# A change to a kernel

A Trainium2 kernel in raw Bass for eight cores. Each change is traced through the code before it is run; then its result is given, and at the end why.

## The inputs

From the reference program:

~~~python
kernel_name = 'mk_recurrent_d1_jaxref_r8_26de62'
~~~

The reference program's inputs, by name, type and shape, before any split over the cores:

~~~text
L0_attn_hidden_states: float32 [2, 1024, 512]
L0_attn_up_w: float32 [128, 512]
L0_attn_gate_w: float32 [128, 512]
L0_attn_local_point: float32 [128]
L0_attn_local_approx_output: float32 [512, 128]
L0_attn_fuse_weight: float32 [512, 128, 6]
L0_attn_discount_factor: float32 [6]
L0_attn_ffn_gate_w: float32 [1248, 512]
L0_attn_ffn_up_w: float32 [1248, 512]
L0_attn_ffn_down_w: float32 [512, 1248]
L0_ffn_gate_t: int32 [1792, 512]
L0_ffn_up_t: int32 [1792, 512]
L0_ffn_down_t: int32 [512, 1792]
L0_ffn_gate_s: float32 [1792]
L0_ffn_up_s: float32 [1792]
L0_ffn_down_s: float32 [512]
~~~

## The kernel

This version passes the check below.

~~~python
import math
from contextlib import ExitStack
import concourse.bass as bass
from concourse import mybir
P = 128
F32 = mybir.dt.float32
F32R = mybir.dt.float32r
F16 = mybir.dt.float16
I32 = mybir.dt.int32
ALU = mybir.AluOpType
ACT = mybir.ActivationFunctionType
CORES = 8
ALL_ROWS = 2048
ROWS = ALL_ROWS // CORES
RT = ROWS // P
H = 512
KT = H // P
S = 128
G = 6
FA, FB = 1792, 1248
JA = FA // P
JB = (FB + P - 1) // P
CW = KT * P
CHUNK = 3 * CW
GATE, UP, DOWN = PARTS = tuple(slice(i * CW, (i + 1) * CW) for i in range(3))
ORDER = "BBBABAABAABAABABAABAAAAB"
UNITS = len(ORDER)
NTH = [ORDER[:u].count(ORDER[u]) for u in range(UNITS)]
UNIT_A = [u for u in range(UNITS) if ORDER[u] == "A"]
UNIT_B = [u for u in range(UNITS) if ORDER[u] == "B"]
assert len(UNIT_A) == JA and len(UNIT_B) == JB
RAW = 6
INTS = 4
WD = 4
WB = 4
HB = 3
WARM = 23
SPLIT = 3
assert ORDER[:SPLIT] == "B" * SPLIT
TERM_AFTER = {u: n // 2 for n, u in enumerate(UNIT_A) if n % 2 == 0}
FUSE_AFTER = {u: n // 2 for n, u in enumerate(UNIT_A) if n % 2 == 1}
PROJECTION, DISTANCE = slice(0, CW), slice(CW, 2 * CW)
PROJECTION_HALVES = (slice(0, CW // 2), slice(CW // 2, CW))
DISTANCE_HALVES = (slice(CW, CW + CW // 2), slice(CW + CW // 2, 2 * CW))
LOCAL_PARTS = DISTANCE_HALVES + (PROJECTION,)
XS = 2.0 ** 11
HALF = H // 2
EPS = 1e-5
KEEP = 2.5
RESULTS = ((0, slice(0, H)), (1, slice(0, HALF)), (1, slice(HALF, H)))
WIDE = 4
GSC, USC, LP, DISC = 0, JA, 2 * JA, 2 * JA + 1
VEC = 2 * JA + 1 + G
def build(nc, x, wA, wB, wlocal, wfuse, vec, dscale, out):
    with ExitStack() as ctx:
        def sb(name, shape, dt):
            return ctx.enter_context(nc.sbuf_tensor(name, shape, dt))
        def psum(name):
            return ctx.enter_context(nc.psum_tensor(name, [P, 512], F32))
        def sem(name):
            return ctx.enter_context(nc.semaphore(name))
        xrow = sb("xrow", [P, RT, H], F32)
        xn = sb("xn", [P, RT, H], F32)
        res = xn
        xhi = sb("xhi", [P, KT, ROWS], F32R)
        xlo = sb("xlo", [P, KT, ROWS], F32R)
        xhi16 = sb("xhi16", [P, KT, ROWS], F16)
        xlo16 = sb("xlo16", [P, KT, ROWS], F16)
        bn = sb("bn", [P, RT, 6], F32)
        mv = sb("mv", [P, RT, 2], F32)
        negm = sb("negm", [P, 1], F32)
        rstd = sb("rstd", [P, RT], F32)
        eps = sb("eps", [P, 1], F32)
        unused = sb("unused", [P, 2], F32)
        ident = sb("ident", [P, P], F32)
        idle = sb("idle", [P, ROWS], F16)
        raw = sb("raw", [P, RAW, CHUNK], F32)
        wint = sb("wint", [P, INTS, 2 * CW], F16)
        wdown = sb("wdown", [P, WD, CW], F32R)
        whi = sb("whi", [P, WB, CHUNK], F32R)
        wlo = sb("wlo", [P, WB, CHUNK], F32R)
        lraw = sb("lraw", [P, 2 * CW], F32)
        lhi = sb("lhi", [P, 2 * CW], F32R)
        llo = sb("llo", [P, 2 * CW], F32R)
        fraw = sb("fraw", [P, G + 1, H], F32)
        fuse_flat = fraw[:, :, :].rearrange("p m h -> p (m h)")
        fhi = sb("fhi", [P, G + 1, H], F32R)
        flo = sb("flo", [P, G + 1, H], F32R)
        vecs = sb("vecs", [P, VEC], F32)
        em = sb("em", [P, G], F32)
        euler = sb("euler", [P, G], F32)
        minus = sb("minus", [P, G], F32)
        dsb = sb("dsb", [P, H], F32)
        sg = sb("sg", [P, 2, ROWS], F32)
        h32 = sb("h32", [P, 2, ROWS], F32)
        hhi = sb("hhi", [P, HB, ROWS], F32R)
        hlo = sb("hlo", [P, HB, ROWS], F32R)
        up = sb("up", [P, 2, ROWS], F32)
        delta = sb("delta", [P, ROWS], F32)
        near = sb("near", [P, ROWS], F32)
        thi = sb("thi", [P, G + 1, ROWS], F32R)
        tlo = sb("tlo", [P, G + 1, ROWS], F32R)
        g = lraw[:, :].rearrange("p (i h) -> p i h", i=RT)
        late = sb("late", [P, H], F32)
        pair = [(psum(f"gate{i}"), psum(f"up{i}")) for i in range(2)]
        turned = ctx.enter_context(nc.psum_tensor("turned", [P, KT, 512], F32))
        acc_a = [turned[:, i, :] for i in range(RT)]
        acc_b = [turned[:, RT + i, :] for i in range(RT)]
        last_banks = [bank[:, 0:HALF] for bank in pair[1]]
        s_x = [sem(f"s_x{i}") for i in range(RT)]
        s_vec = sem("s_vec")
        s_ds = sem("s_ds")
        s_local = [sem(f"s_local{i}") for i in range(3)]
        s_fuse = [sem(f"s_fuse{n}") for n in range(G // 2 + 1)]
        s_part = [[sem(f"s_part{u}_{p}") for p in range(3)] for u in range(SPLIT)]
        s_raw = [sem(f"s_raw{i}") for i in range(RAW)]
        s_out = [sem(f"s_out{i}") for i in range(RT + 1)]
        s_eps = sem("s_eps")
        s_idle = sem("s_idle")
        s_xhi16 = sem("s_xhi16")
        s_xlo16 = sem("s_xlo16")
        s_scales = sem("s_scales")
        s_zero = sem("s_zero")
        s_id = sem("s_id")
        s_bn = sem("s_bn")
        s_ag = sem("s_ag")
        s_sd = sem("s_sd")
        s_neg = sem("s_neg")
        s_rs = sem("s_rs")
        s_xn_pool = sem("s_xn_pool")
        s_xn_dve = sem("s_xn_dve")
        s_T = sem("s_T")
        s_xhi_act = sem("s_xhi_act")
        s_xhi_dve = sem("s_xhi_dve")
        s_xlo = sem("s_xlo")
        s_dhi = sem("s_dhi")
        s_dlo = sem("s_dlo")
        s_phi = sem("s_phi")
        s_plo = sem("s_plo")
        s_em = sem("s_em")
        s_pow = sem("s_pow")
        s_fhi = sem("s_fhi")
        s_flo = sem("s_flo")
        s_int = sem("s_int")
        s_wdown = sem("s_wdown")
        s_whi = [sem(f"s_whi{p}") for p in range(3)]
        s_wlo = [sem(f"s_wlo{p}") for p in range(3)]
        s_gate = sem("s_gate")
        s_up = sem("s_up")
        s_silu = sem("s_silu")
        s_free = sem("s_free")
        s_hhi = sem("s_hhi")
        s_hlo = sem("s_hlo")
        s_down = sem("s_down")
        s_dve = sem("s_dve")
        s_term = sem("s_term")
        s_ascaled = sem("s_ascaled")
        s_g = sem("s_g")
        s_s = sem("s_s")
        s_res = sem("s_res")
        block = ctx.enter_context(nc.Block())
        def banks(u):
            return pair[(u + 1) % 2]
        def landed(u, part):
            if u < SPLIT:
                return s_part[u][part], 16
            return s_raw[u % RAW], 16 * (u // RAW + (u % RAW >= SPLIT))
        def both(n):
            return slice(2 * n, 2 * n + 2)
        @block.sync
        def _(sp):
            def source(u):
                n = NTH[u]
                return (wA if ORDER[u] == "A" else wB)[:, n * CHUNK:(n + 1) * CHUNK]
            def target(u):
                to = raw[:, u % RAW, :]
                return to.bitcast(I32) if ORDER[u] == "A" else to
            for i in range(RT):
                sp.dma_start(xrow[:, i, :], x[i * P:(i + 1) * P, :]).then_inc(s_x[i], 16)
            for n, part in enumerate(LOCAL_PARTS):
                sp.dma_start(lraw[:, part], wlocal[:, part]).then_inc(s_local[n], 16)
            def third(u, p):
                sp.dma_start(target(u)[:, PARTS[p]], source(u)[:, PARTS[p]]).then_inc(s_part[u][p], 16)
            sp.wait_ge(s_x[0], 16)
            third(0, 0)
            third(0, 1)
            sp.dma_start(vecs[:, :], vec).then_inc(s_vec, 16)
            for u in (1, 2):
                third(u, 0)
                third(u, 1)
            third(0, 2)
            sp.dma_start(target(SPLIT), source(SPLIT)).then_inc(s_raw[SPLIT % RAW], 16)
            third(1, 2)
            third(2, 2)
            for u in range(SPLIT + 1, UNITS):
                before = u - RAW
                if before >= 0:
                    if ORDER[before] == "A":
                        sp.wait_ge(s_int, NTH[before] + 1)
                        sp.wait_ge(s_wdown, NTH[before] + 1)
                    else:
                        for p in range(3):
                            sp.wait_ge(s_wlo[p], NTH[before] + 1)
                sp.dma_start(target(u), source(u)).then_inc(s_raw[u % RAW], 16)
                if u in FUSE_AFTER and FUSE_AFTER[u] % 2 == 0:
                    m = FUSE_AFTER[u]
                    pieces = slice(m * H, min(m + 2, G + 1) * H)
                    sp.dma_start(fuse_flat[:, pieces], wfuse[:, pieces]).then_inc(s_fuse[m // 2], 16)
            sp.dma_start(dsb[:, :], dscale).then_inc(s_ds, 16)
            for n, (i, cols) in enumerate(RESULTS):
                sp.wait_ge(s_res, n + 1)
                sp.dma_start(out[i * P:(i + 1) * P, cols], res[:, i, cols]).then_inc(s_out[n], 16)
            for n in range(len(RESULTS)):
                sp.wait_ge(s_out[n], 16)
        @block.gpsimd
        def _(pool):
            pool.memset(ident[:, :], 0.0).then_inc(s_zero, 1)
            pool.wait_ge(s_zero, 1)
            pool.affine_select(out=ident[:, :], in_=ident[:, :], compare_op=ALU.not_equal, fill=1.0, base=0,
                               pattern=[[-1, P]], channel_multiplier=1).then_inc(s_id, 1)
            pool.memset(euler[:, :], math.e).then_inc(s_pow, 1)
            pool.wait_ge(s_neg, 1)
            pool.wait_ge(s_rs, 1)
            pool.tensor_scalar(xn[:, 0, 0:HALF], xrow[:, 0, 0:HALF], negm[:, 0:1], rstd[:, 0:1], ALU.add, ALU.mult)\
                .then_inc(s_xn_pool, 1)
            for n, part in enumerate(DISTANCE_HALVES):
                pool.wait_ge(s_local[n], 16)
                pool.tensor_scalar(lhi[:, part], lraw[:, part], 1.0, 1.0, ALU.mult, ALU.mult).then_inc(s_dhi, 1)
            for n, part in enumerate(DISTANCE_HALVES):
                pool.wait_ge(s_dhi, n + 1)
                pool.tensor_tensor(llo[:, part], lraw[:, part], lhi[:, part].bitcast(F32), ALU.subtract).then_inc(s_dlo, 1)
            pool.wait_ge(s_vec, 16)
            pool.tensor_scalar(minus[:, :], vecs[:, DISC:DISC + G], -1.0, 1.0, ALU.mult, ALU.mult).then_inc(s_pow, 1)
            pool.wait_ge(s_pow, 2)
            pool.tensor_tensor(minus[:, 1:G], minus[:, 1:G], vecs[:, DISC:DISC + G - 1], ALU.add).then_inc(s_pow, 1)
            pool.wait_ge(s_pow, 3)
            pool.tensor_tensor(em[:, :], euler[:, :], minus[:, :], ALU.pow).then_inc(s_em, 1)
        @block.scalar
        def _(act):
            def integers_down(u):
                a = NTH[u]
                act.wait_ge(*landed(u, 2))
                if a >= WD:
                    act.wait_ge(s_down, UNIT_A[a - WD] + 1)
                act.activation(wdown[:, a % WD, :], raw[:, u % RAW, DOWN].bitcast(I32), ACT.Copy).then_inc(s_wdown, 1)
            def weights_high(u, p):
                b = NTH[u]
                act.wait_ge(*landed(u, p))
                if b >= WB and p == 0:
                    act.wait_ge(s_down, UNIT_B[b - WB] + 1)
                act.activation(whi[:, b % WB, PARTS[p]], raw[:, u % RAW, PARTS[p]], ACT.Copy).then_inc(s_whi[p], 1)
            def fuse_high(m):
                act.wait_ge(s_fuse[m // 2], 16)
                act.activation(fhi[:, m, :], fraw[:, m, :], ACT.Copy).then_inc(s_fhi, 1)
            act.wait_ge(s_eps, 1)
            act.activation(unused[:, 0:1], eps[:, :], ACT.Sqrt)
            for i in range(RT):
                act.wait_ge(s_ag, i + 1)
                act.activation(rstd[:, i:i + 1], mv[:, i, 1:2], ACT.Sqrt, bias=eps[:, 0:1]).then_inc(s_sd, 1)
                if i == 0:
                    act.activation(negm[:, :], mv[:, 0, 0:1], ACT.Copy, scale=-1.0).then_inc(s_neg, 1)
            act.activation(unused[:, 1:2], eps[:, :], ACT.Silu)
            for k in (1, 3):
                act.wait_ge(s_T, k + 1)
                act.activation(xhi[:, k, :], turned[:, k, 0:ROWS], ACT.Copy).then_inc(s_xhi_act, 1)
            act.wait_ge(s_local[2], 16)
            for part in PROJECTION_HALVES:
                act.activation(lhi[:, part], lraw[:, part], ACT.Copy).then_inc(s_phi, 1)
            weights_high(0, 0)
            weights_high(0, 1)
            for n in range(2):
                act.wait_ge(s_xlo, n + 1)
                act.activation(xhi16[:, both(n), :], turned[:, both(n), 0:ROWS], ACT.Copy, scale=XS).then_inc(s_xhi16, 1)
            weights_high(1, 0)
            weights_high(1, 1)
            for u in range(UNITS):
                coming = ORDER[u + 2] if u + 2 < UNITS else None
                if u == UNIT_A[0]:
                    act.wait_ge(s_scales, 2)
                act.wait_ge(s_gate, u + 2)
                act.activation(sg[:, u % 2, :], banks(u)[0][:, 0:ROWS], ACT.Silu,
                               scale=vecs[:, GSC + NTH[u]:GSC + NTH[u] + 1] if ORDER[u] == "A" else 1.0).then_inc(s_silu, 1)
                if coming == "B":
                    weights_high(u + 2, 0)
                act.wait_ge(s_free, u + 2)
                if u >= HB:
                    act.wait_ge(s_down, u - HB + 1)
                act.activation(hhi[:, u % HB, :], h32[:, u % 2, :], ACT.Copy).then_inc(s_hhi, 1)
                if coming == "A":
                    integers_down(u + 2)
                if coming == "B":
                    weights_high(u + 2, 1)
                if u < SPLIT:
                    weights_high(u, 2)
                if coming == "B" and u + 2 >= SPLIT:
                    weights_high(u + 2, 2)
                if u in FUSE_AFTER:
                    fuse_high(FUSE_AFTER[u])
            for i in range(RT):
                act.wait_ge(s_ascaled, i + 1)
                act.activation(g[:, i, :], g[:, i, :], ACT.Silu).then_inc(s_g, 1)
        @block.vector
        def _(dve):
            steps = [0]
            def link(ins):
                steps[0] += 1
                ins.then_inc(s_dve, 1)
                dve.wait_ge(s_dve, steps[0])
            def stats(i):
                dve.wait_ge(s_x[i], 16)
                dve.bn_stats(bn[:, i, :], xrow[:, i, :]).then_inc(s_bn, 1)
            def aggregate(i):
                dve.wait_ge(s_bn, i + 1)
                dve.bn_aggr(mv[:, i, :], bn[:, i, :]).then_inc(s_ag, 1)
            def inverse(i):
                dve.wait_ge(s_sd, i + 1)
                dve.reciprocal(rstd[:, i:i + 1], rstd[:, i:i + 1]).then_inc(s_rs, 1)
            def normalised(i, cols):
                dve.tensor_scalar(xn[:, i, cols], xrow[:, i, cols], mv[:, i, 0:1], rstd[:, i:i + 1], ALU.subtract, ALU.mult)\
                    .then_inc(s_xn_dve, 1)
            def projection_low():
                dve.wait_ge(s_phi, 2)
                dve.tensor_tensor(llo[:, PROJECTION], lraw[:, PROJECTION], lhi[:, PROJECTION].bitcast(F32), ALU.subtract)\
                    .then_inc(s_plo, 1)
            def weights_low(u, p):
                b, part = NTH[u], PARTS[p]
                if b >= WB and p == 0:
                    dve.wait_ge(s_down, UNIT_B[b - WB] + 1)
                dve.wait_ge(s_whi[p], b + 1)
                dve.tensor_tensor(wlo[:, b % WB, part], raw[:, u % RAW, part], whi[:, b % WB, part].bitcast(F32),
                                  ALU.subtract).then_inc(s_wlo[p], 1)
            def integers(u):
                a = NTH[u]
                dve.wait_ge(*landed(u, 1))
                if a >= INTS:
                    dve.wait_ge(s_up, UNIT_A[a - INTS] + 2)
                dve.tensor_scalar(wint[:, a % INTS, :], raw[:, u % RAW, 0:2 * CW].bitcast(I32), 1.0, None, ALU.mult)\
                    .then_inc(s_int, 1)
            def fuse_low(m):
                dve.wait_ge(s_fhi, m + 1)
                dve.tensor_tensor(flo[:, m, :], fraw[:, m, :], fhi[:, m, :].bitcast(F32), ALU.subtract).then_inc(s_flo, 1)
            def local_out():
                distance, projection = banks(-1)
                dve.wait_ge(s_vec, 16)
                dve.wait_ge(s_gate, 1)
                dve.tensor_scalar(delta[:, :], distance[:, 0:ROWS], vecs[:, LP:LP + 1], None, ALU.subtract).then_inc(s_dve, 1)
                dve.wait_ge(s_up, 1)
                dve.tensor_scalar(up[:, 0, :], projection[:, 0:ROWS], 1.0, None, ALU.mult).then_inc(s_free, 1)
                steps[0] += 1
                dve.wait_ge(s_dve, steps[0])
                dve.wait_ge(s_free, 1)
            def nearby():
                link(dve.scalar_tensor_tensor(out=near[:, :], in0=delta[:, :], scalar=KEEP, in1=delta[:, :],
                                              op0=ALU.is_le, op1=ALU.mult))
                link(dve.scalar_tensor_tensor(out=near[:, :], in0=delta[:, :], scalar=-KEEP, in1=near[:, :],
                                              op0=ALU.is_ge, op1=ALU.mult))
            def term(m):
                old, new = up[:, (m + 1) % 2, :], up[:, m % 2, :]
                if m:
                    if m == 1:
                        dve.wait_ge(s_em, 1)
                    link(dve.scalar_tensor_tensor(out=new, in0=old, scalar=em[:, m - 1:m], in1=(near if m == 5 else delta)[:, :],
                                                  op0=ALU.mult, op1=ALU.mult))
                link(dve.tensor_scalar(thi[:, m, :], new, 1.0, None, ALU.mult))
                dve.tensor_tensor(tlo[:, m, :], new, thi[:, m, :].bitcast(F32), ALU.subtract).then_inc(s_term, 1)
            dve.memset(idle[:, :], 0.0).then_inc(s_idle, 1)
            dve.memset(eps[:, :], EPS).then_inc(s_eps, 1)
            stats(0)
            aggregate(0)
            stats(1)
            inverse(0)
            aggregate(1)
            dve.wait_ge(s_rs, 1)
            normalised(0, slice(HALF, H))
            inverse(1)
            dve.wait_ge(s_rs, 2)
            normalised(1, slice(0, HALF))
            normalised(1, slice(HALF, H))
            for k in (0, 2):
                dve.wait_ge(s_T, k + 1)
                dve.tensor_scalar(xhi[:, k, :], turned[:, k, 0:ROWS], 1.0, None, ALU.mult).then_inc(s_xhi_dve, 1)
            for n in range(2):
                dve.wait_ge(s_xhi_act, n + 1)
                dve.wait_ge(s_xhi_dve, n + 1)
                dve.tensor_tensor(xlo[:, both(n), :], turned[:, both(n), 0:ROWS], xhi[:, both(n), :].bitcast(F32), ALU.subtract)\
                    .then_inc(s_xlo, 1)
            projection_low()
            weights_low(0, 0)
            weights_low(0, 1)
            local_out()
            weights_low(1, 0)
            weights_low(1, 1)
            dve.wait_ge(s_vec, 16)
            for scales in (slice(GSC, GSC + JA), slice(USC, USC + JA)):
                dve.tensor_scalar(vecs[:, scales], vecs[:, scales], 1.0 / XS, None, ALU.mult).then_inc(s_scales, 1)
            dve.wait_ge(s_scales, 2)
            for u in range(UNITS):
                coming = ORDER[u + 2] if u + 2 < UNITS else None
                dve.wait_ge(s_up, u + 2)
                dve.wait_ge(s_silu, u + 1)
                dve.scalar_tensor_tensor(out=h32[:, u % 2, :], in0=banks(u)[1][:, 0:ROWS],
                                         scalar=vecs[:, USC + NTH[u]:USC + NTH[u] + 1] if ORDER[u] == "A" else 1.0,
                                         in1=sg[:, u % 2, :], op0=ALU.mult, op1=ALU.mult).then_inc(s_free, 1)
                if u == 0:
                    for n in range(2):
                        dve.wait_ge(s_xhi16, n + 1)
                        dve.scalar_tensor_tensor(out=xlo16[:, both(n), :], in0=turned[:, both(n), 0:ROWS], scalar=XS,
                                                 in1=xhi16[:, both(n), :], op0=ALU.mult, op1=ALU.subtract).then_inc(s_xlo16, 1)
                if coming == "A":
                    integers(u + 2)
                if coming == "B":
                    weights_low(u + 2, 0)
                dve.wait_ge(s_hhi, u + 1)
                dve.tensor_tensor(hlo[:, u % HB, :], h32[:, u % 2, :], hhi[:, u % HB, :].bitcast(F32), ALU.subtract)\
                    .then_inc(s_hlo, 1)
                if coming == "B":
                    weights_low(u + 2, 1)
                if u < SPLIT:
                    weights_low(u, 2)
                if coming == "B" and u + 2 >= SPLIT:
                    weights_low(u + 2, 2)
                if u == SPLIT:
                    nearby()
                if u in TERM_AFTER:
                    term(TERM_AFTER[u])
                if u in FUSE_AFTER:
                    fuse_low(FUSE_AFTER[u])
            dve.wait_ge(s_ds, 16)
            dve.wait_ge(s_down, UNIT_A[-1] + 1)
            for i in range(RT):
                dve.tensor_tensor(g[:, i, :], acc_a[i][:, :], dsb[:, :], ALU.mult).then_inc(s_ascaled, 1)
            def scaled(dst, part, i, cols):
                link(dve.tensor_tensor(dst, part, g[:, i, cols], ALU.mult))
            dve.wait_ge(s_g, RT)
            every = slice(0, H)
            for i in range(RT):
                dve.wait_ge(s_s, i + 1)
                scaled(res[:, i, :], acc_b[i][:, :], i, every)
                whole = dve.tensor_tensor(res[:, i, :], res[:, i, :], xrow[:, i, :], ALU.add)
                if i == 0:
                    whole.then_inc(s_res, 1)
                else:
                    link(whole)
            for n, (i, cols) in enumerate(RESULTS[1:]):
                dve.wait_ge(s_s, RT + n + 1)
                scaled(late[:, cols], last_banks[n], i, cols)
                dve.tensor_tensor(res[:, i, cols], res[:, i, cols], late[:, cols], ALU.add).then_inc(s_res, 1)
        @block.tensor
        def _(pe):
            def keep_warm(n):
                for _ in range(n):
                    pe.matmul(pair[1][0][:, 0:ROWS], idle[:, 0:P], idle[:, :], start=True, stop=True)
            def times(bank, w, rows, first=False, final=False):
                for k in range(KT):
                    ins = pe.matmul(bank[:, 0:ROWS], w[:, k * P:(k + 1) * P], rows[:, k, :],
                                    start=(first and k == 0), stop=(final and k == KT - 1))
                return ins
            def some(bank, w, rows, k, first=False, final=False):
                return pe.matmul(bank[:, 0:ROWS], w[:, k * P:(k + 1) * P], rows[:, k, :], start=first, stop=final)
            def local_and_first():
                distance, projection = banks(-1)
                gate, up_bank = banks(0)
                for k in range(KT):
                    pe.wait_ge(s_dhi, k // 2 + 1)
                    pe.wait_ge(s_xhi_act if k % 2 else s_xhi_dve, k // 2 + 1)
                    some(distance, lhi[:, DISTANCE], xhi, k, first=(k == 0))
                pe.wait_ge(s_dlo, 1)
                for k in (0, 1):
                    some(distance, llo[:, DISTANCE], xhi, k)
                pe.wait_ge(s_xlo, 1)
                for k in (0, 1):
                    some(distance, lhi[:, DISTANCE], xlo, k)
                pe.wait_ge(s_dlo, 2)
                for k in (2, 3):
                    some(distance, llo[:, DISTANCE], xhi, k)
                for k in range(KT):
                    pe.wait_ge(s_phi, k // 2 + 1)
                    some(projection, lhi[:, PROJECTION], xhi, k, first=(k == 0))
                pe.wait_ge(s_xlo, 2)
                some(distance, lhi[:, DISTANCE], xlo, 2)
                some(distance, lhi[:, DISTANCE], xlo, 3, final=True).then_inc(s_gate, 1)
                times(projection, lhi[:, PROJECTION], xlo)
                pe.wait_ge(s_plo, 1)
                times(projection, llo[:, PROJECTION], xhi, final=True).then_inc(s_up, 1)
                pe.wait_ge(s_whi[0], 1)
                times(gate, whi[:, 0, GATE], xhi, first=True)
                times(gate, whi[:, 0, GATE], xlo)
                pe.wait_ge(s_whi[1], 1)
                times(up_bank, whi[:, 0, UP], xhi, first=True)
                pe.wait_ge(s_wlo[0], 1)
                times(gate, wlo[:, 0, GATE], xhi, final=True).then_inc(s_gate, 1)
                times(up_bank, whi[:, 0, UP], xlo)
                pe.wait_ge(s_wlo[1], 1)
                times(up_bank, wlo[:, 0, UP], xhi, final=True).then_inc(s_up, 1)
            def gate_up(u):
                n = NTH[u]
                pe.wait_ge(s_free, u)
                gate, up_bank = banks(u)
                if ORDER[u] == "A":
                    w = wint[:, n % INTS, :]
                    pe.wait_ge(s_int, n + 1)
                    if n == 0:
                        pe.wait_ge(s_xlo16, 2)
                    times(gate, w[:, GATE], xhi16, first=True)
                    times(gate, w[:, GATE], xlo16, final=True).then_inc(s_gate, 1)
                    times(up_bank, w[:, UP], xhi16, first=True)
                    times(up_bank, w[:, UP], xlo16, final=True).then_inc(s_up, 1)
                else:
                    hi, lo = whi[:, n % WB, :], wlo[:, n % WB, :]
                    pe.wait_ge(s_wlo[0], n + 1)
                    times(gate, hi[:, GATE], xhi, first=True)
                    times(gate, hi[:, GATE], xlo)
                    times(gate, lo[:, GATE], xhi, final=True).then_inc(s_gate, 1)
                    pe.wait_ge(s_wlo[1], n + 1)
                    times(up_bank, hi[:, UP], xhi, first=True)
                    times(up_bank, hi[:, UP], xlo)
                    times(up_bank, lo[:, UP], xhi, final=True).then_inc(s_up, 1)
            def down_passes(u):
                n = NTH[u]
                if ORDER[u] == "A":
                    wd = wdown[:, n % WD, :]
                    return [(hhi, wd), (hlo, wd)]
                wd = whi[:, n % WB, DOWN]
                return [(hhi, wd), (hlo, wd), (hhi, wlo[:, n % WB, DOWN])]
            def down(u):
                n = NTH[u]
                pe.wait_ge(s_hlo, u + 1)
                if ORDER[u] == "A":
                    pe.wait_ge(s_wdown, n + 1)
                    acc, last = acc_a, n == JA - 1
                else:
                    pe.wait_ge(s_wlo[2], n + 1)
                    if n == 0:
                        pe.wait_ge(s_xlo16, 2)
                    acc, last = acc_b, False
                passes = down_passes(u)
                for i in range(RT):
                    for p, (h, w) in enumerate(passes):
                        ins = pe.matmul(acc[i][:, :], h[:, u % HB, i * P:(i + 1) * P], w,
                                        start=(n == 0 and p == 0), stop=(last and p == len(passes) - 1))
                ins.then_inc(s_down, 1)
            def taylor(bank, i, cols, terms, start, final):
                rows = slice(i * P, (i + 1) * P)
                for m in terms:
                    for p, (a, w) in enumerate(((thi, fhi), (tlo, fhi), (thi, flo))):
                        ins = pe.matmul(bank, a[:, m, rows], w[:, m, cols], start=(start and m == terms[0] and p == 0),
                                        stop=(final and m == terms[-1] and p == 2))
                return ins
            def last_down(bank, i, cols):
                rows, u = slice(i * P, (i + 1) * P), UNITS - 1
                passes = down_passes(u)
                for p, (h, w) in enumerate(passes):
                    ins = pe.matmul(bank, h[:, u % HB, rows], w[:, cols], start=False, stop=(p == len(passes) - 1))
                return ins
            pe.wait_ge(s_idle, 1)
            keep_warm(WARM)
            pe.wait_ge(s_id, 1)
            for k in (2, 3, 0, 1):
                if k < KT // 2:
                    pe.wait_ge(s_xn_pool, 1)
                else:
                    pe.wait_ge(s_xn_dve, 1)
                pe.transpose(turned[:, k, 0:P], xn[:, 0, k * P:(k + 1) * P], ident[:, :])
            for k in range(KT):
                pe.wait_ge(s_xn_dve, k // 2 + 2)
                pe.transpose(turned[:, k, P:2 * P], xn[:, 1, k * P:(k + 1) * P], ident[:, :]).then_inc(s_T, 1)
            local_and_first()
            for u in range(1, UNITS):
                gate_up(u)
                if u >= 2:
                    down(u - 2)
            down(UNITS - 2)
            pe.wait_ge(s_wlo[2], JB)
            pe.wait_ge(s_term, G + 1)
            pe.wait_ge(s_flo, G + 1)
            every = slice(0, H)
            taylor(acc_b[0], 0, every, range(G + 1), False, False)
            pe.wait_ge(s_hlo, UNITS)
            last_down(acc_b[0], 0, every).then_inc(s_s, 1)
            taylor(acc_b[1], 1, every, range(WIDE), False, True).then_inc(s_s, 1)
            pe.wait_ge(s_free, UNITS)
            for bank, (i, cols) in zip(last_banks, RESULTS[1:]):
                taylor(bank, i, cols, range(WIDE, G + 1), True, False)
                last_down(bank, i, cols).then_inc(s_s, 1)
def kernel(**inputs):
    import numpy as np
    import concourse.bacc as bacc
    from concourse.bass_utils import run_bass_kernel_spmd as run
    def pad_tiles(w, tiles):
        return np.concatenate([w, np.zeros((tiles * P - w.shape[0], w.shape[1]), w.dtype)])
    def first(w, tiles):
        return pad_tiles(w, tiles).reshape(tiles, P, KT, P).transpose(3, 0, 2, 1).reshape(P, tiles, CW)
    def second(w, tiles):
        return pad_tiles(w.T, tiles).reshape(tiles, P, H).transpose(1, 0, 2)
    def chunks(gate, up, down, tiles):
        return np.stack([first(gate, tiles), first(up, tiles), second(down, tiles)], axis=2).reshape(P, tiles * CHUNK)
    a = {k: np.asarray(v) for k, v in inputs.items()}
    shared = {
        "wA": chunks(a["L0_ffn_gate_t"], a["L0_ffn_up_t"], a["L0_ffn_down_t"], JA),
        "wB": chunks(a["L0_attn_ffn_gate_w"], a["L0_attn_ffn_up_w"], a["L0_attn_ffn_down_w"], JB),
        "wlocal": np.concatenate([first(a["L0_attn_up_w"], 1)[:, 0], first(a["L0_attn_gate_w"], 1)[:, 0]], axis=1),
        "wfuse": np.concatenate([a["L0_attn_local_approx_output"].T[:, None], a["L0_attn_fuse_weight"].transpose(1, 2, 0)],
                                axis=1).reshape(P, (G + 1) * H),
        "vec": np.concatenate([a["L0_ffn_gate_s"].reshape(JA, P).T, a["L0_ffn_up_s"].reshape(JA, P).T,
                               a["L0_attn_local_point"].reshape(P, 1),
                               np.broadcast_to(a["L0_attn_discount_factor"], (P, G))], axis=1),
        "dscale": np.broadcast_to(a["L0_ffn_down_s"], (P, H)),
    }
    shared = {k: np.ascontiguousarray(v) for k, v in shared.items()}
    rows = a["L0_attn_hidden_states"].reshape(CORES, ROWS, H)
    maps = [{"x": np.ascontiguousarray(rows[c]), **shared} for c in range(CORES)]
    nc = bacc.Bacc("TRN2", target_bir_lowering=False, num_devices=CORES)
    order = ("x", "wA", "wB", "wlocal", "wfuse", "vec", "dscale")
    args = [nc.dram_tensor(f"in_{k}", maps[0][k].shape, mybir.dt.from_np(maps[0][k].dtype), kind="ExternalInput").ap()
            for k in order]
    out = nc.dram_tensor("out", (ROWS, H), F32, kind="ExternalOutput").ap()
    build(nc, *args, out)
    r = run(nc, [{f"in_{k}": v for k, v in m.items()} for m in maps], core_ids=list(range(CORES)))
    return np.concatenate([r.results[c]["out"] for c in range(CORES)]).reshape(2, ALL_ROWS // 2, H)
~~~

## The check

Each version is built for the chip and then run in the instruction-level simulator with its race detector on. The run must end, and the outputs must be finite and agree with the reference within bounds. A version can fail by a data race, a semaphore race, a deadlock, NaN or inf, wrong values, a read of memory that it has not written, or a refusal by the build. The simulator fills memory that was never written with NaN and refuses most reads of bytes that still belong to an earlier tile.

## Change 1, to the kernel above

~~~diff
--- before.py
+++ after.py
@@ -71,7 +71,7 @@
         negm = sb("negm", [P, 1], F32)
         rstd = sb("rstd", [P, RT], F32)
         eps = sb("eps", [P, 1], F32)
-        unused = sb("unused", [P, 2], F32)
+        unused = sb("unused", [P, 4], F32)
         ident = sb("ident", [P, P], F32)
         idle = sb("idle", [P, ROWS], F16)
         raw = sb("raw", [P, RAW, CHUNK], F32)
@@ -111,8 +111,10 @@
         s_vec = sem("s_vec")
         s_ds = sem("s_ds")
         s_local = [sem(f"s_local{i}") for i in range(3)]
-        s_fuse = [sem(f"s_fuse{n}") for n in range(G // 2 + 1)]
+        s_fuse = [sem(f"s_fuse{n}") for n in range(G // 3 + 1)]
         s_part = [[sem(f"s_part{u}_{p}") for p in range(3)] for u in range(SPLIT)]
+        s_downs = sem("s_downs")
+        s_touch = sem("s_touch")
         s_raw = [sem(f"s_raw{i}") for i in range(RAW)]
         s_out = [sem(f"s_out{i}") for i in range(RT + 1)]
         s_eps = sem("s_eps")
@@ -162,6 +164,8 @@
         def banks(u):
             return pair[(u + 1) % 2]
         def landed(u, part):
+            if 0 < u < SPLIT and PARTS[part] == DOWN:
+                return s_downs, 16
             if u < SPLIT:
                 return s_part[u][part], 16
             return s_raw[u % RAW], 16 * (u // RAW + (u % RAW >= SPLIT))
@@ -190,8 +194,8 @@
                 third(u, 1)
             third(0, 2)
             sp.dma_start(target(SPLIT), source(SPLIT)).then_inc(s_raw[SPLIT % RAW], 16)
-            third(1, 2)
-            third(2, 2)
+            downs = wB.rearrange("p (n c) -> p n c", c=CHUNK)[:, 1:SPLIT, DOWN]
+            sp.dma_start(raw[:, 1:SPLIT, DOWN], downs).then_inc(s_downs, 16)
             for u in range(SPLIT + 1, UNITS):
                 before = u - RAW
                 if before >= 0:
@@ -202,10 +206,10 @@
                         for p in range(3):
                             sp.wait_ge(s_wlo[p], NTH[before] + 1)
                 sp.dma_start(target(u), source(u)).then_inc(s_raw[u % RAW], 16)
-                if u in FUSE_AFTER and FUSE_AFTER[u] % 2 == 0:
+                if u in FUSE_AFTER and FUSE_AFTER[u] % 3 == 0:
                     m = FUSE_AFTER[u]
-                    pieces = slice(m * H, min(m + 2, G + 1) * H)
-                    sp.dma_start(fuse_flat[:, pieces], wfuse[:, pieces]).then_inc(s_fuse[m // 2], 16)
+                    pieces = slice(m * H, min(m + 3, G + 1) * H)
+                    sp.dma_start(fuse_flat[:, pieces], wfuse[:, pieces]).then_inc(s_fuse[m // 3], 16)
             sp.dma_start(dsb[:, :], dscale).then_inc(s_ds, 16)
             for n, (i, cols) in enumerate(RESULTS):
                 sp.wait_ge(s_res, n + 1)
@@ -250,8 +254,10 @@
                     act.wait_ge(s_down, UNIT_B[b - WB] + 1)
                 act.activation(whi[:, b % WB, PARTS[p]], raw[:, u % RAW, PARTS[p]], ACT.Copy).then_inc(s_whi[p], 1)
             def fuse_high(m):
-                act.wait_ge(s_fuse[m // 2], 16)
+                act.wait_ge(s_fuse[m // 3], 16)
                 act.activation(fhi[:, m, :], fraw[:, m, :], ACT.Copy).then_inc(s_fhi, 1)
+            for n, w in enumerate((wlocal, wB)):
+                act.dma_start(unused[0:P // 8, 2 + n:3 + n], w.rearrange("(e r) c -> e r c", r=8)[:, 0, 0:1]).then_inc(s_touch, 16)
             act.wait_ge(s_eps, 1)
             act.activation(unused[:, 0:1], eps[:, :], ACT.Sqrt)
             for i in range(RT):
~~~

### Trace

1. The hunks in order.
   - `unused` grows from [P, 2] to [P, 4] F32.
   - `s_fuse` shrinks from 4 to `G // 3 + 1` = 3 semaphores. `s_downs` and `s_touch` are new.
   - `landed` returns `(s_downs, 16)` for units 1 and 2, part DOWN.
   - On SP, `third(1, 2)` and `third(2, 2)` become one DMA from a rearranged `wB` into `raw[:, 1:SPLIT, DOWN]`.
   - On SP, the fuse DMA goes out at every third m, with up to three pieces.
   - On ACT, `fuse_high` waits on `s_fuse[m // 3]`. Two small DMAs on the ACT queue write `unused` columns 2 and 3 and increment `s_touch`.

2. Space. The large tensors in bytes per partition:
   - xrow, xn, xhi, xlo: 16384; the two 16-bit copies: 4096; ident and idle: 1024; running sum 21504.
   - raw 36864 gives 58368; wint and wdown 16384 give 74752; whi and wlo 49152 give 123904.
   - lraw, lhi, llo 12288 give 136192; fraw, fhi, flo 43008 give 179200.
   - dsb 2048, sg and h32 4096, hhi and hlo 6144 give 191488; up, delta, near 4096 give 195584.
   - thi and tlo 14336 give 209920; late 2048 gives 211968.
   - The small ones after the change: vecs 140, bn 48, mv 16, negm 4, rstd 8, eps 4, unused 16, and em, euler, minus 72, which is 308. The total is 212276.
   
   With each small tensor rounded up to 32 bytes the small group is 480 and the total 212448, and `unused` occupies 32 bytes both before and after. It fits either way.

3. Semaphore count. Lists: s_x 2, s_local 3, s_fuse 3, s_part 9, s_raw 6, s_out 3, s_whi 3, s_wlo 3, together 32. The singles number under 50. That is far below 256. `s_part[1][2]` and `s_part[2][2]` are now never incremented. Does anything still wait on them? Every use goes through `landed`. For u = 1 or 2 with part 2, the test `0 < u < SPLIT and PARTS[part] == DOWN` compares slice(1024, 1536) with itself and returns `s_downs` first. For u = 0, part 2, it falls through to `s_part[0][2]`, which `third(0, 2)` still increments. No stale wait remains.

4. Merged DMA, addresses. CHUNK = 1536 and ORDER starts "BBB", so NTH of units 1 and 2 is 1 and 2, both from wB. The old sources were `wB[:, 1536:3072]` and `wB[:, 3072:4608]` with columns 1024:1536 of each. The new source is `wB.rearrange("p (n c) -> p n c", c=CHUNK)[:, 1:SPLIT, DOWN]`, whose n = 1, 2 are those chunks (wB has 10 × 1536 columns, so the split is exact). Its shape is [128, 2, 512]. The target `raw[:, 1:SPLIT, DOWN]` is slots 1 and 2, the same shape, F32 on both sides, with partitions in dim 0 only. The operand is legal on the SP queue: no cast, last dim contiguous, 128 partitions.

5. Does the merged write overlap the separate thirds of units 1 and 2? Those write columns 0:512 and 512:1024 of slots 1 and 2; the merged one writes 1024:1536. The pattern spans slot 2's first columns without naming them, so no byte is shared. Nothing wrote these bytes before.

6. Readers of the merged bytes. `weights_high(1, 2)` and `weights_high(2, 2)` run on ACT in loop trips u = 1 and 2, after `act.wait_ge(s_downs, 16)`. One DMA is the only incrementer, so 16 means the whole transfer has landed, both slots. DVE's `weights_low(u, 2)` reads raw after `dve.wait_ge(s_whi[p], b + 1)` with b = 1, 2, which follows the ACT read and thus the DMA. The PE reads `whi` and `wlo` after `s_wlo[2]`.

7. Reuse of slots 1 and 2. At u = 7, before = 1, a B unit: SP waits `s_wlo[p] >= 2` for all p. `s_wlo[2]` reaching 2 implies weights_low(1, 2), hence s_whi[2] ≥ 2, hence s_downs. At u = 8, before = 2: s_wlo[p] ≥ 3, likewise. `s_raw[1]` and `s_raw[2]` get their first increments at u = 7 and 8, where `landed` asks 16 * (1 + 0) = 16. At u = 13 it asks 32. Slot 3: u = 3 asks 16 * (0 + 1) = 16 and u = 9 asks 32. The merge touches none of these.

8. Progress. The merged DMA is issued before the first SP wait of the unit loop (u = 6, before = 0), so it depends only on `s_x[0]`. No cycle arises.

9. Fuse regrouping. UNIT_A is 3, 5, 6, 8, 9, 11, 12, 14, 16, 17, 19, 20, 21, 22, so FUSE_AFTER = {5:0, 8:1, 11:2, 14:3, 17:4, 20:5, 22:6}. DMAs go out at u = 5 (m = 0), u = 14 (m = 3) and u = 22 (m = 6). Pieces: 0 to 3H, 3H to 6H, 6H to min(9, 7)H = 7H. All seven are covered once, with semaphores 0, 1, 2. Is index 3 of `s_fuse` ever asked for? `m // 3` for m = 0..6 gives 0, 0, 0, 1, 1, 1, 2. Each fires once to 16, and each wait asks 16.

10. Timing of these. ACT's `fuse_high(0)` comes at trip 5 and needs the DMA after source(5), which SP reaches with no slot wait. `fuse_high(3)` at trip 14 needs the SP loop through u = 14, whose wait is on unit 8 (`s_int`, `s_wdown`), produced at ACT and DVE trip 6. `fuse_high(6)` at trip 22 needs unit 16 consumed, which happens at trip 14. No circular wait. DVE's `fuse_low(m)` reads fraw after `s_fhi >= m + 1`, so after the landing. PE still waits `s_flo >= 7`.

11. ACT DMAs. `w.rearrange("(e r) c -> e r c", r=8)[:, 0, 0:1]` of a 128-row tensor gives [16, 1]; the destination `unused[0:16, 2:3]` or `3:4` is [16, 1]. Both are F32, and ACT is an HWDGE issuer with no cast or transpose. Sources are inputs that are only read. The `n` and `w` loop names shadow nothing that the ACT helpers use.

12. Do they collide with the activations on `unused`? These write columns 0 and 1; the DMAs write 2 and 3, each a column of its own. Nothing reads `unused`. A DMA below 512 B does a read-modify-write by the skill's DMA page, but no named byte is shared and no value there matters.

13. `s_touch` gets 16 twice from two DMAs in flight. A semaphore race needs a wait that either can meet, and no line waits on `s_touch`. No SP or ACT line waits for these DMAs at the end, yet they go out before ACT's first wait and write memory that nobody reuses. Whether an unwaited DMA is itself reported, the Trainium skill does not say; no conflicting access exists.

14. Weighing. The riskiest new access is the merged DOWN transfer, closed by `act.wait_ge(*landed(u, p))` resolving to `s_downs >= 16` with a single incrementer. The small residual doubt is the unwaited `s_touch` pair. Values and order are otherwise those of the earlier version, so the forecast is a pass.

Verdict before the run: it passes the check (chance of passing: 90 in 100).

### Result

The version was refused by the build.

~~~text
ValueError: Your last dimension for in_wlocal ap.ap=[[8192, 16]] isn't contiguous! This results in O(n) DMAs for 1 element each. Fix or silence with `dma_start(..., allow_slow_non_contiguous=True)` or `with nc.allow_non_contiguous_dma(reason=...)`, which add [1, 1] padding
  line 623, in kernel: build(nc, *args, out)
  line 242, in build: @block.scalar
  line 260, in _: act.dma_start(unused[0:P // 8, 2 + n:3 + n], w.rearrange("(e r) c -> e r c", r=8)[:, 0, 0:1]).then_inc(s_touch, 16)
~~~

## Trying a fix

The build refuses the ACT-queue DMA whose source is `w.rearrange("(e r) c -> e r c", r=8)[:, 0, 0:1]`. `in_wlocal` has rows of 2 * CW = 1024 elements, so every eighth row gives a step of 8192 and `P // 8` = 16 of them. The column slice `0:1` has one element and drops out of the pattern, leaving `[[8192, 16]]`, whose last dimension steps 8192. Step 11 checked only shape, dtype and queue. The same line with `wB`, rows of 15360 elements, would leave a step of 122880 and 16. One repair, without opting out, is to keep a contiguous last dimension for both sources. Reading two neighbouring columns does that and keeps the 16 rows touched; the destination then needs columns 2 to 5 of `unused`, so that tensor grows to six. The merged DOWN source already ends in 512 contiguous elements.

~~~diff
--- before.py
+++ after.py
@@ -72,5 +72,5 @@
         rstd = sb("rstd", [P, RT], F32)
         eps = sb("eps", [P, 1], F32)
-        unused = sb("unused", [P, 4], F32)
+        unused = sb("unused", [P, 6], F32)
         ident = sb("ident", [P, P], F32)
         idle = sb("idle", [P, ROWS], F16)
@@ -258,5 +258,5 @@
                 act.activation(fhi[:, m, :], fraw[:, m, :], ACT.Copy).then_inc(s_fhi, 1)
             for n, w in enumerate((wlocal, wB)):
-                act.dma_start(unused[0:P // 8, 2 + n:3 + n], w.rearrange("(e r) c -> e r c", r=8)[:, 0, 0:1]).then_inc(s_touch, 16)
+                act.dma_start(unused[0:P // 8, 2 + 2 * n:4 + 2 * n], w.rearrange("(e r) c -> e r c", r=8)[:, 0, 0:2]).then_inc(s_touch, 16)
             act.wait_ge(s_eps, 1)
             act.activation(unused[:, 0:1], eps[:, :], ACT.Sqrt)
~~~

Each source becomes 16 rows of two adjacent elements, so the last dimension has step 1 and the refusal should go. The destinations are columns 2:4 and 4:6, apart from each other and from activation columns 0 and 1. `unused` takes 24 bytes per partition, still within 32. The refusal could have hidden a complaint about the `s_touch` pair, which no line waits for, or about the merged DOWN transfer; neither has a conflicting access, so a pass is likely. Chance of passing: 88 in 100.

The patched version failed with a semaphore race.

~~~text
SemaphoreRace: The program ends on core 0 but no engine of the core is ordered after these semaphore increments. Wait for each on core 0 before the program ends (a plain Pool drain also waits for Pool's own DMAs):
  semaphore $120 s_touch: Activation (I-172) (incremented it to 16), Activation (I-173) (incremented it to 32)
~~~

### A second try, on top of the first

The run shows that the first fault is gone: the build accepts the two-element rows, and a second fault that it hid now appears. The ACT queue issues two DMAs, one from `wlocal` and one from `wB`, and each adds 16 to `s_touch`, to 16 and then 32. Change 1 adds that `.then_inc(s_touch, 16)` and no wait for it. Every other DMA is waited for, the outputs by SP's closing waits on `s_out[n]`, but no engine is ordered after these two, so core 0 may end with them in flight. Step 13 saw the missing wait and left it open. A repair that waits on the shared `s_touch` must wait for the full count of 32, which only both DMAs together reach. The end of the ACT program fits: ACT issued them, and a wait there holds back none of its work.

~~~diff
--- before.py
+++ after.py
@@ -306,4 +306,5 @@
                 act.wait_ge(s_ascaled, i + 1)
                 act.activation(g[:, i, :], g[:, i, :], ACT.Silu).then_inc(s_g, 1)
+            act.wait_ge(s_touch, 32)
         @block.vector
         def _(dve):
~~~

The wait for 32 orders ACT after both increments before the program ends, which is what the message asks for. The two DMAs are the only incrementers and depend on nothing, so the count is reached and no deadlock can arise; the wait follows ACT's last activation. The message names only `s_touch`, and the other new semaphore, `s_downs`, is waited for by `landed`. What remains is a value or race fault reported only later, which the traced order makes unlikely. Chance of passing: 95 in 100.

The patched version passed the check.

The run confirms both parts together: the two-element rows build, and `act.wait_ge(s_touch, 32)` puts ACT after both DMAs; it was not run on a chip. This cures both faults and gives up only the one-element width. Each source still has 16 short runs, now of 8 bytes instead of 4, so the widening meets the build's test and leaves the number of runs as it was. SP's closing waits could have held the wait too. Whether the `wB` line needed widening was not tested alone. "Step 11 checked only shape, dtype and queue" is false: it also checked read-only sources and loop names.

## Why change 1 failed

Two rules decide the case. The builder's own message gives the first: a DMA's last dimension has to be contiguous unless the call opts out, and in a DRAM source like this one a dimension of size 1 does not count as one. Before the change every DMA moved runs of adjacent columns.

The second comes from the message of the first try's run: when a core's program ends, some engine of that core has to be ordered after each DMA's semaphore increment. Before the change every DMA's semaphore had a wait.

On a chip. The build refuses this version, so no program exists and nothing reaches a chip.

The trace in hindsight. Step 11 went wrong. It found the shape `[16, 1]` on both sides and never wrote out the steps. Step 4 had checked "last dim contiguous" for the merged DOWN transfer; the same test on `[:, 0, 0:1]` gives a single element per strided row, the one-descriptor-per-element form that the Trainium skill's DMA rules warn about. That pattern deserved the main doubt.

Step 13 came close to the second fault. It saw that no line waits on `s_touch`, but looked for a conflicting access and a wait that either DMA could meet. Its sentence "A semaphore race needs a wait that either can meet" is false: the check reported a semaphore race with no wait at all. The increments themselves have to be ordered before the program ends, whoever uses the bytes. Step 14 called this a small doubt and put the main risk in the merged transfer, which the patched version keeps. The forecast of a pass was false on both counts.

To carry over. When a change adds a DMA, write out the [step, count] pairs of its DRAM side without the size-1 dimensions and check that the last one left has step 1, or that the call opts out; a single column picked from strided rows there fails this test. Then find the wait (or, for Pool's own DMAs, the plain Pool drain, as the message says) that orders some engine after its increment before the program ends, even where nothing reads the data.
